# A change to a kernel

A Trainium2 kernel in Tile. Each change is traced through the code before it is run; then its result is given, and at the end why.

## The inputs

The reference program's inputs, by name, type and shape:

~~~text
x: float32 [8, 1024, 512]
cond_1024: float32 [8, 512]
L0_cond_base_layer: float32 [512, 512]
L0_cond_w1: float32 [512, 512]
L0_cond_b1: float32 [512]
L0_cond_w2: float32 [512, 8192]
L0_cond_b2: float32 [8192]
L0_cond_ln_g: float32 [512]
L0_cond_ln_b: float32 [512]
L1_cond_weight: float32 [512, 512]
~~~

## The kernel

This version passes the check below.

~~~python
from contextlib import ExitStack
import concourse.bass as bass
import concourse.tile as tile
from concourse import mybir
from concourse._compat import with_exitstack
F32 = mybir.dt.float32
F32R = mybir.dt.float32r
AF = mybir.ActivationFunctionType
ALU = mybir.AluOpType
AX = mybir.AxisListType
PSUM = bass.MemoryType.PSUM
P = 128
NB = 8
NT = 1024
D = 512
KC = D // P
HT = 512
NHALF = NT // HT
HD = D // 2
LN_EPS = 1e-5
D_EPS = 1e-8
SCALE = float(1.0 / D ** 0.5)
NFILL = 4
WARM = 12
@with_exitstack
def cond_resid_kernel(ctx: ExitStack, tc: tile.TileContext, small, cond, condrows, consts,
                      weight, w1, baseT, base, b2rows, w2, x, out):
    nc = tc.nc
    def mm(*args, **kw):
        tc.keep_in_program_order(nc.tensor.matmul(*args, **kw))
    def turn(*args):
        tc.keep_in_program_order(nc.tensor.transpose(*args))
    pin = tc.keep_in_program_order
    class InOrder:
        on = True
        def __init__(self, engine):
            self.engine = engine
        def __getattr__(self, op):
            f = getattr(self.engine, op)
            return lambda *a, **kw: pin(f(*a, **kw)) if InOrder.on else f(*a, **kw)
    ve, se, sy = InOrder(nc.vector), InOrder(nc.scalar), InOrder(nc.sync)
    ppool = ctx.enter_context(tc.tile_pool(name="ppool", bufs=2))
    big = ctx.enter_context(tc.tile_pool(name="big", bufs=9))
    dram = ctx.enter_context(tc.tile_pool(name="dram", bufs=1, space=bass.MemoryType.DRAM))
    acc = ctx.enter_context(tc.tile_pool(name="acc", bufs=4, space=PSUM))
    making = ctx.enter_context(ExitStack())
    cp = making.enter_context(tc.tile_pool(name="cp", bufs=1))
    npool = making.enter_context(tc.tile_pool(name="npool", bufs=2))
    setup = ctx.enter_context(ExitStack())
    misc = setup.enter_context(tc.tile_pool(name="misc", bufs=2, space=PSUM))
    xps = setup.enter_context(tc.tile_pool(name="xps", bufs=1, space=PSUM))
    sp = setup.enter_context(tc.tile_pool(name="sp", bufs=1))
    def big_tile(name, dtype=F32):
        return big.tile([P, KC, D], dtype, tag="big", name=name)
    w_sb = cp.tile([P, KC, D], F32, name="w_sb")
    b_raw = big_tile("b_raw")
    sm = cp.tile([P, 44 + P], F32, name="sm")
    scr = big_tile("scr")
    cnd, ae, xab, drow = scr[:NB, 0, :], scr[:NB, 1, :], scr[:, 2, :], scr[:, 3, :]
    sy.dma_start(sm, small)
    sy.dma_start(cnd, cond)
    for at in (slice(0, 2), slice(2, 4)):
        sy.dma_start(w_sb[:, at, :], weight[:, at, :])
        sy.dma_start(b_raw[:, at, :], baseT[:, at, :])
    w1_sb = big_tile("w1_sb")
    sy.dma_start(w1_sb, w1)
    cst = cp.tile([P, consts.shape[1]], F32, name="cst")
    lng, lnb, b1 = sm[:, 0:4], sm[:, 4:8], sm[:, 8:12]
    condT = sm[:, 12:44].rearrange("p (k b) -> p k b", b=NB)
    ident = sm[:, 44:44 + P]
    neg_a, neg_t, neg_d, neg_u, upper = (cst[:, 2 * P + i:2 * P + i + 1] for i in range(5))
    onehot = cst[:, 2 * P + 5:2 * P + 5 + 2]
    mask = cst[:, 2 * P + 5 + NB:2 * P + 5 + NB + 4]
    zero = sp.tile([P, P], mybir.dt.bfloat16, name="zero")
    ve.memset(zero, 0.0)
    warm = misc.tile([P, D], F32, tag="misc", name="warm")
    def keep_warm(count):
        for _ in range(count):
            mm(warm.rearrange("p (a c) -> p a c", c=P), zero,
               zero.unsqueeze(1).to_broadcast([P, D // P, P]), start=True, stop=True)
    keep_warm(WARM)
    eps_d = cp.tile([P, 1], F32, name="eps_d")
    ve.memset(eps_d, D_EPS)
    eps_l = cp.tile([NB, 1], F32, name="eps_l")
    ve.memset(eps_l, LN_EPS)
    root = cp.tile([NB, 1], F32, name="root")
    se.activation(root, eps_l, AF.Sqrt)
    hT = sp.tile([P, KC, 2, 32], F32, name="hT")
    nc.gpsimd.memset(hT, 0.0)
    bh = cp.tile([P, KC, D], F32R, name="bh")
    bl = cp.tile([P, KC, D], F32R, name="bl")
    wsq = big_tile("wsq")
    ysT = cp.tile([P, KC, NB], F32, name="ysT")
    ysq = sp.tile([P, KC, 4, NB], F32, name="ysq")
    def right_tiles(name):
        h = npool.tile([P, 2, D], F32R, tag="nh", name=f"nh_{name}")
        l = npool.tile([P, 2, D], F32R, tag="nl", name=f"nl_{name}")
        return h, l
    right0 = [right_tiles(f"0_{j}") for j in range(2)]
    n0 = [tuple(t[:, k % 2, :] for t in right0[k // 2]) for k in range(KC)]
    def round_yw(k):
        se.mul(n0[k][0], w_sb[:, k, :], ysT[:, k, 0:1])
    def rest_yw(k):
        h, l = n0[k]
        ve.scalar_tensor_tensor(l, w_sb[:, k, :], ysT[:, k, 0:1], h.bitcast(F32),
                                           ALU.mult, ALU.subtract)
    def twice_i(k):
        blk = b_raw[:, k, k * P:(k + 1) * P]
        ve.scalar_tensor_tensor(blk, ident, 2.0, blk, ALU.mult, ALU.add)
    def round_b(k, lo=0, hi=D, by=se.copy):
        (by(bh[:, k, lo:hi], b_raw[:, k, lo:hi]))
    def rest_b(k):
        ve.tensor_sub(bl[:, k, :], b_raw[:, k, :], bh[:, k, :].bitcast(F32))
    def square_w(k):
        se.activation(wsq[:, k, :], w_sb[:, k, :], AF.Square)
    def newton_rsqrt(v, sd, shape, name):
        r = sp.tile(shape, F32, name=f"r_{name}")
        ve.reciprocal(r, sd)
        t = sp.tile(shape, F32, name=f"t_{name}")
        ve.tensor_mul(t, r, r)
        ve.tensor_mul(t, t, v)
        ve.tensor_scalar(t, t, -0.5, 1.5, ALU.mult, ALU.add)
        return r, t
    ve.tensor_scalar_mul(ysT, condT, SCALE)
    st = sp.tile([NB, 6], F32, name="st")
    ve.bn_stats(st, cnd)
    mv = sp.tile([NB, 2], F32, name="mv")
    ve.bn_aggr(mv, st)
    sd = sp.tile([NB, 1], F32, name="sd")
    se.activation(sd, mv[:, 1:2], AF.Sqrt, bias=eps_l)
    round_yw(0)
    ve_l = sp.tile([NB, 1], F32, name="ve_l")
    ve.tensor_scalar(ve_l, mv[:, 1:2], 1.0, LN_EPS, ALU.mult, ALU.add)
    r, t = newton_rsqrt(ve_l, sd, [NB, 1], "l")
    rstd = sp.tile([NB, 1], F32, name="rstd")
    ve.tensor_mul(rstd, r, t)
    ve.tensor_scalar(ae, cnd, mv[:, 0:1], rstd, ALU.subtract, ALU.mult)
    round_yw(1)
    twice_i(0)
    round_b(0, 0, P, ve.tensor_copy)
    round_b(0, P, D)
    twice_i(1)
    round_b(1)
    rest_yw(0)
    rest_b(0)
    rest_yw(1)
    rest_b(1)
    for k in range(KC):
        square_w(k)
    ysr = ysT.unsqueeze(2).to_broadcast([P, KC, 4, NB])
    ve.tensor_mul(ysq, ysr, ysr)
    def base_mms(ps, c, k, nhl, last):
        h, l = nhl
        for i, (s, m) in enumerate(((bh, h), (bh, l), (bl, h))):
            mm(ps, s[:, k, c * P:(c + 1) * P], m, start=(k == 0 and i == 0),
               stop=(last and k == KC - 1 and i == 2))
    pg = [acc.tile([P, D], F32, tag="acc", name=f"pg_{c}") for c in range(KC)]
    def first_base(k, cs=range(KC)):
        for c in cs:
            base_mms(pg[c], c, k, n0[k], True)
    q = {0: big_tile("q_0")}
    def keep_first(cs):
        for c in cs:
            se.copy(q[0][:, c, :], pg[c])
    def tmp_tile(name, shape=(P, D), dtype=F32):
        t = npool.tile([P, 2, D], dtype, tag="n", name=name, bufs=4)
        return t[:, 0, :]
    class RowsProduct:
        def __init__(self, lhsT, rhs, name):
            self.pq = misc.tile([P, D], F32, tag="misc", name=f"pq_{name}")
            for j in range(KC):
                mm(self.pq[32 * j:32 * j + 32, :], lhsT[:, j].rearrange("p m b -> p (m b)"),
                   rhs[:, j, :], start=True, stop=True)
            self.name = name
        def keep(self):
            self.q = tmp_tile(f"q_{self.name}")
            se.copy(self.q, self.pq)
        def turn(self):
            self.pt = misc.tile([P, KC, P], F32, tag="misc", name=f"pt_{self.name}")
            for o in range(KC):
                turn(self.pt[:, o, :], self.q[:, o * P:(o + 1) * P], ident)
        def sums(self):
            s = sp.tile([P, KC, NB], F32, name=f"s_{self.name}")
            for o in range(KC):
                ve.tensor_reduce(
                    s[:, o, :], self.pt[:, o, :].rearrange("p (j m b) -> p m b j", j=KC, m=4)[:, 0],
                    AX.X, ALU.add)
            return s
    pa = misc.tile([P, KC, NB], F32, tag="misc", name="pa")
    for k in range(KC):
        turn(pa[:, k, :], ae[:, k * P:(k + 1) * P], ident[:NB, :NB])
    keep_warm(5)
    for i, (s, m) in enumerate(((bh, n0[0][0]), (bh, n0[0][1]), (bl, n0[0][0]))):
        for c in range(KC):
            mm(pg[c], s[:, 0, c * P:(c + 1) * P], m, start=(i == 0), stop=False)
    aeT = sp.tile([P, KC, 4, NB], F32, name="aeT")
    ve.tensor_mul(aeT, pa.unsqueeze(2).to_broadcast([P, KC, 4, NB]),
                  lng.unsqueeze(2).unsqueeze(3).to_broadcast([P, KC, 4, NB]))
    ve.tensor_add(aeT, aeT, lnb.unsqueeze(2).unsqueeze(3).to_broadcast([P, KC, 4, NB]))
    round_yw(2)
    twice_i(2)
    round_b(2)
    twice_i(3)
    round_yw(3)
    rest_yw(2)
    rest_b(2)
    first_base(1, (0, 1))
    rv = RowsProduct(ysq, wsq, "v")
    rv.keep()
    round_b(3)
    first_base(1, (2, 3))
    rv.turn()
    rest_yw(3)
    rz = RowsProduct(aeT, w1_sb, "z")
    v = rv.sums()
    sv = sp.tile([P, KC, NB], F32, name="sv")
    se.activation(sv, v, AF.Sqrt, bias=eps_d)
    rz.keep()
    se.activation(root, root, AF.Gelu)
    ve.tensor_scalar(v, v, 1.0, D_EPS, ALU.mult, ALU.add)
    r, t = newton_rsqrt(v, sv, [P, KC, NB], "d")
    dT = tmp_tile("dT").rearrange("p (k m b) -> p k m b", k=KC, m=16)
    ve.tensor_mul(dT, r.unsqueeze(2).to_broadcast([P, KC, 16, NB]),
                  t.unsqueeze(2).to_broadcast([P, KC, 16, NB]))
    rest_b(3)
    first_base(2, (0, 1))
    rz.turn()
    z = rz.sums()
    ve.tensor_add(z, z, b1.unsqueeze(2).to_broadcast([P, KC, NB]))
    for r in range(2):
        se.activation(
            hT[:, :, r, :].rearrange("p k (u m b) -> p k u m b", u=2, m=2)[:, :, :, r],
            z.unsqueeze(2).to_broadcast([P, KC, 2, NB]), AF.Gelu)
    first_base(2, (2,))
    pdr = misc.tile([P, D], F32, tag="misc", name="pdr")
    for o in range(KC):
        turn(pdr[:, o * P:(o + 1) * P], dT[:, o].rearrange("p m b -> p (m b)"), ident)
    work = ppool.tile([P, KC, D], F32R, tag="pl", name="work")
    turns = [0]
    def work_tile():
        turns[0] += 1
        return work[:, turns[0] % KC, :]
    dh = work_tile()
    se.copy(dh, pdr)
    ve.tensor_copy(drow, pdr)
    d_out = dram.tile([NB, D], F32, name="d_out")
    nc.gpsimd.dma_start(d_out, drow[:NB, :])
    dst = sp.tile([P, D], F32R, name="dst")
    sel = sp.tile([P, 2, P], F32R, name="sel")
    onesb = sp.tile([P, 2, P], F32R, name="onesb")
    d_all = {}
    def bcast_d(b):
        pd = misc.tile([P, D], F32, tag="misc", name=f"pd_{b}")
        mm(pd, onesb[:, b, :], dst, start=True, stop=True)
        d_all[b] = pd
    def load_d(b):
        t = npool.tile([P, 2, D], F32, tag="d", name=f"d_{b}", bufs=1)
        for i in range(2):
            d_all[b + i] = t[:, i, :]
            nc.gpsimd.dma_start(t[:, i, :], d_out[b + i:b + i + 1, :].to_broadcast([P, D]))
    def n_half(b, j):
        n = npool.tile([P, 2, D], F32, tag="n", name=f"n_{b}_{j}", bufs=4)
        for kk in range(2):
            k = 2 * j + kk
            ve.scalar_tensor_tensor(n[:, kk, :], w_sb[:, k, :], ysT[:, k, b:b + 1],
                                           d_all[b], ALU.mult, ALU.mult)
        blk = n.rearrange("p k (c i) -> p (k c) i", i=P)[:, 2 * j:2 * j + 6:5, :]
        ve.tensor_add(blk, blk, ident.unsqueeze(1).to_broadcast([P, 2, P]))
        return n
    def round_right(n, name, wide=True):
        h, l = right_tiles(name)
        ats = (slice(0, 2),) if wide else (0, 1)
        for at in ats:
            se.copy(h[:, at, :], n[:, at, :])
        def rest():
            for at in ats:
                ve.tensor_sub(l[:, at, :], n[:, at, :], h[:, at, :].bitcast(F32))
            return h, l
        return rest
    def split_right(n, name):
        return round_right(n, name)()
    left = {1: (bh[:, 0:2, 0:HD], bl[:, 0:2, 0:HD]),
            2: (bh[:, 2:4, 0:HD], bl[:, 2:4, 0:HD]),
            4: (bh[:, 2:4, HD:D], bl[:, 2:4, HD:D])}
    sraw = {}
    a11, a21 = b_raw[:, 0:2, 0:HD], b_raw[:, 0:2, HD:D]
    a12, a22 = b_raw[:, 2:4, 0:HD], b_raw[:, 2:4, HD:D]
    def left_raw(i):
        if i == 5:
            sraw["s"] = big_tile("sraw").rearrange("p k (u i) -> p k u i", u=2)
        s1, s2, s3, s4 = (sraw["s"][:, u] for u in range(4))
        s, x, y, op = {5: (s1, a21, a22, ve.tensor_add), 6: (s2, s1, a11, ve.tensor_sub),
                       3: (s4, a12, s2, ve.tensor_sub), 7: (s3, a11, a21, ve.tensor_sub)}[i]
        op(s, x, y)
        h = cp.tile([P, 2, HD], F32R, name=f"sh_{i}")
        se.copy(h, s)
        sraw[i] = s, h
    def left_rest(i):
        s, h = sraw[i]
        l = cp.tile([P, 2, HD], F32R, name=f"sl_{i}")
        ve.tensor_sub(l, s, h.bitcast(F32))
        left[i] = h, l
    px = [xps.tile([P, D], F32, name=f"px_{h}") for h in range(2)]
    todo = [(h, r, k) for h in (1, 0) for r in range(2) for k in range(KC)]
    rows = ppool.tile([P, KC, D], F32, tag="ph", name="rows")
    crow, b2r = rows[:, 0, :], rows[:, 1:3, :]
    def w2_group():
        h, r, k = todo.pop(0)
        t = big_tile(f"w2_{h}_{r}_{k}")
        sy.dma_start(t, w2[h, r, k])
        if len(todo) == 15:
            sy.dma_start(cst, consts)
        if len(todo) == 8:
            sy.dma_start(crow, condrows)
            sy.dma_start(b2r, b2rows)
        for j in range(4):
            mm(px[h][32 * j:32 * j + 32, :], hT[:, k, r, :], t[:, j, :],
               start=(r == 0 and k == 0), stop=(r == 1 and k == KC - 1))
    def with_bias(h):
        ve.tensor_add(xab, px[h], b2r[:, h, :])
        return xab
    def split(src):
        hi, s = work_tile(), work_tile()
        se.copy(hi, src)
        ve.scalar_tensor_tensor(s, hi.bitcast(F32), neg_u, src, ALU.mult, ALU.add)
        return s
    kept = {}
    def stack(srcs, neg, name, g):
        ps = misc.tile([P, D], F32, tag="misc", name=f"ps_{name}{g}")
        for i, src in enumerate(srcs):
            mm(ps, sel[:, g, :], src, start=(i == 0), stop=(i == len(srcs) - 1))
        hi = work_tile()
        se.copy(hi, ps)
        def rest():
            s = sp.tile([P, D], F32R, name=f"st_{name}{g}")
            ve.scalar_tensor_tensor(s, hi.bitcast(F32), neg, ps, ALU.mult, ALU.add)
            kept[name, g] = dram.tile([P, D], F32R, name=f"kept_{name}{g}")
            nc.gpsimd.dma_start(kept[name, g], s)
            return s
        return rest
    def rank_t():
        xb = with_bias(1)
        by = tmp_tile("by")
        ve.scalar_tensor_tensor(by, crow, SCALE, xb, ALU.mult, ALU.mult)
        hi, s = work_tile(), work_tile()
        se.copy(hi, by)
        yield
        ve.scalar_tensor_tensor(s, hi.bitcast(F32), neg_u, by, ALU.mult, ALU.add)
        by = s.bitcast(F32)
        yield
        pb = misc.tile([P, KC, P], F32, tag="misc", name="pb")
        for k in range(KC):
            turn(pb[:, k, :], by[:, k * P:(k + 1) * P], ident)
        byT = work_tile().rearrange("p (k c) -> p k c", k=KC)
        se.copy(byT, pb)
        yield
        pt = misc.tile([P, D], F32, tag="misc", name="pt_t")
        for k in range(KC):
            for i, w in enumerate((wh, wl)):
                mm(pt, byT[:, k, :], w[:, k, :], start=(k == 0 and i == 0),
                   stop=(k == KC - 1 and i == 1))
        t = tmp_tile("t")
        ve.tensor_mul(t, pt, drow)
        ve.scalar_tensor_tensor(t, xb, upper, t, ALU.mult, ALU.add)
        th, tl = work_tile(), work_tile()
        se.copy(th, t)
        yield
        ve.tensor_sub(tl, t, th.bitcast(F32))
        yield
        for g in range(2):
            done = stack((th, tl), neg_t, "t", g)
            yield
            stt[g] = done()
            yield
    def times_d(b, c):
        ve.tensor_mul(q[b][:, c, :], q[b][:, c, :], d_all[b])
    def add_base():
        blk = q[0].rearrange("p k (c i) -> p (k c) i", i=P)[:, 0:16:5, :]
        ve.scalar_tensor_tensor(blk, ident.unsqueeze(1).to_broadcast([P, KC, P]), 2.0, blk,
                                ALU.mult, ALU.add)
        nc.gpsimd.dma_start(q[0], base, accum_op=ALU.add)
    def round_w(k):
        se.copy(wh[:, k, :], w_sb[:, k, :])
    def rest_w(k):
        ve.tensor_sub(wl[:, k, :], w_sb[:, k, :], wh[:, k, :].bitcast(F32))
    tm = {}
    def mask_t():
        tm[0] = sp.tile([P, D], F32R, name="tm_0")
        ve.tensor_scalar_mul(tm[0], stt[0].bitcast(F32), mask[:, 0:1])
    def rank_first(c):
        ps = misc.tile([P, D], F32, tag="misc", name=f"pr_0_{c}")
        mm(ps, sa[0][:, c * P:(c + 1) * P], tm[0], start=True, stop=True)
        ve.tensor_add(q[0][:, c, :], ps, q[0][:, c, :])
    fold = {}
    def load_rank(b):
        for name in ("a", "t"):
            g, i = divmod(b, 4)
            fold[name, b] = npool.tile([P, D], F32R, tag=f"f{name}", name=f"f{name}_{b}", bufs=2)
            for c in range(KC):
                nc.gpsimd.dma_start(fold[name, b][32 * c:32 * c + 32, :],
                                    kept[name, g][32 * i:32 * i + 32, :])
    def rank_term(b):
        ps = [acc.tile([P, D], F32, tag="acc", name=f"pr_{b}_{c}") for c in range(KC)]
        for c in range(KC):
            at = slice(32 * c, 32 * c + 32)
            mm(ps[c], fold["a", b][at, c * P:(c + 1) * P], fold["t", b][at, :],
               start=True, stop=True)
        for c in range(KC):
            ve.tensor_add(q[b][:, c, :], ps[c], q[b][:, c, :])
    class Base:
        def __init__(self, b):
            self.b, self.n, self.at, self.ps = b, [], 0, {}
        def add(self, hl):
            self.n += [(hl[0][:, kk, :], hl[1][:, kk, :]) for kk in range(2)]
        def units(self, count):
            if not self.at:
                q[self.b] = big_tile(f"q_{self.b}")
            for _ in range(count):
                j, c, kk = self.at // 8, self.at // 2 % KC, self.at % 2
                k = 2 * j + kk
                if k == 0:
                    self.ps[c] = acc.tile([P, D], F32, tag="acc", name=f"pq_{self.b}_{c}")
                base_mms(self.ps[c], c, k, self.n[k], True)
                if k == KC - 1:
                    se.copy(q[self.b][:, c, :], self.ps[c])
                self.at += 1
    class Pair:
        ORDER = (1, 2, 5, 6, 3, 7, 4)
        def __init__(self, b):
            self.b = b
            self.todo = [(p, s) for p in self.ORDER for s in range(2)]
            self.n, self.rest, self.right, self.bank = {}, {}, {}, {}
        def sums(self, p):
            n, b = self.n, self.b
            if p == 1:
                return n["t"]
            if p == 2:
                return n["21"]
            if p == 3:
                return n["22"]
            if p == 5:
                r, a, c = n["t"], n["12"], n["t"]
            elif p == 6:
                r, a, c = n["t"], n["22"], n["t"]
            elif p == 7:
                r, a, c = n["12"], n["22"], n["12"]
            else:
                r, a, c = n["21"], n["21"], n["t"]
            ve.tensor_sub(r, a, c)
            return r
        def make_n(self, p):
            if p in (1, 2, 5, 6):
                key, i, j = {1: ("t", 0, 0), 2: ("21", 0, 1), 5: ("12", 1, 0), 6: ("22", 1, 1)}[p]
                self.n[key] = n_half(self.b + i, j)
        def round(self, p):
            self.rest[p] = round_right(self.sums(p), f"{self.b}_p{p}")
        def finish(self, p):
            self.right[p] = self.rest[p]()
        def early(self, p):
            InOrder.on = True
            self.make_n(p)
            InOrder.on = False
        def prepare(self, p):
            self.round(p)
            self.finish(p)
        def product(self, p, s, bank, first):
            (lh, ll), (rh, rl) = left[p], self.right[p]
            at = slice(s * P, (s + 1) * P)
            for kk in range(2):
                for i, (a, m) in enumerate(((lh, rh), (lh, rl), (ll, rh))):
                    mm(bank, a[:, kk, at], m[:, kk, :], start=(first and kk == 0 and i == 0),
                       stop=(kk == 1 and i == 2), skip_group_check=not first)
        def unit(self):
            p, s = self.todo.pop(0)
            b, w, z = self.b, ("w", s), ("z", s)
            key = w if p in (1, 6, 7, 4) else z
            first = p in (1, 5, 2)
            if first:
                self.bank[key] = acc.tile([P, D], F32, tag="acc", name=f"pp_{b}_{p}_{s}")
            if (p, s) in ((1, 0), (6, 0)):
                i = b + (p == 6)
                q[i] = big_tile(f"q_{i}")
            bank = self.bank[key]
            self.product(p, s, bank, first)
            c11, c21 = q[b][:, s, :], q[b][:, 2 + s, :]
            c12, c22 = (q[b + 1][:, s, :], q[b + 1][:, 2 + s, :]) if b + 1 in q else (None, None)
            if p == 1:
                se.copy(c11, bank)
            elif p == 5:
                se.copy(c21, bank)
            elif p == 6:
                se.copy(c12, bank)
            elif p == 3:
                ve.tensor_add(c12, bank, c12)
            elif p == 7:
                se.copy(c22, bank)
                ve.tensor_add(c22, c22, c21)
            elif p == 2:
                ve.tensor_add(c11, bank, c11)
            else:
                se.copy(c21, bank)
        def units(self, count):
            for _ in range(count):
                self.unit()
    ph, pl = {}, {}
    def p_tiles(b):
        ph[b] = ppool.tile([P, KC, D], F32R, tag="ph", name=f"ph_{b}")
        pl[b] = ppool.tile([P, KC, D], F32R, tag="pl", name=f"pl_{b}")
    def split_p(b, j, part=None):
        at = slice(2 * j, 2 * j + 2)
        if part != 1:
            se.copy(ph[b][:, at, :], q[b][:, at, :])
        if part != 0:
            ve.tensor_sub(pl[b][:, at, :], q[b][:, at, :], ph[b][:, at, :].bitcast(F32))
    xs = {}
    raw = {}
    def load_x(b, h):
        raw[b, h] = big_tile(f"x_{b}_{h}")
        sy.dma_start(raw[b, h], x[b, h])
    def split_x(b, j, part=None):
        t = raw[b, j // 2][:, :, (j % 2) * 2 * P:(j % 2 + 1) * 2 * P]
        if part != 1:
            xs[b, j] = big.tile([P, 2, KC, 2 * P], F32R, tag="big", name=f"xs_{b}_{j}")
            se.copy(xs[b, j][:, 0], t)
        if part != 0:
            hi, lo = xs[b, j][:, 0], xs[b, j][:, 1]
            if b == 0 and j:
                se.mul(lo, hi.bitcast(F32), -1.0)
                nc.gpsimd.dma_start(lo, x[b, j // 2][:, :, (j % 2) * 2 * P:(j % 2 + 1) * 2 * P],
                                    accum_op=ALU.add)
            else:
                ve.tensor_sub(lo, t, hi.bitcast(F32))
    stt, sa = [None, None], [None, None]
    wh = ppool.tile([P, KC, D], F32R, tag="ph", name="wh")
    wl = ppool.tile([P, KC, D], F32R, tag="pl", name="wl")
    for k in range(2):
        round_w(k)
    rest_w(0)
    first_base(2, (3,))
    w2_group()
    nc.gpsimd.tensor_copy(onesb, onehot.unsqueeze(2).to_broadcast([P, 2, P]))
    nc.gpsimd.tensor_copy(sel, cst[:, 0:2 * P].rearrange("p (g c) -> p g c", g=2))
    ve.scalar_tensor_tensor(dst, dh.bitcast(F32), neg_d, drow, ALU.mult, ALU.add)
    rest_w(1)
    load_d(2)
    first_base(3, (0,))
    bcast_d(1)
    bcast_d(0)
    first_base(3, (1, 2, 3))
    base1, n1 = Base(1), {}
    def round1(j):
        n1[j] = round_right(n1[j], f"1_{j}", False)
    n1[0] = n_half(1, 0)
    round1(0)
    n1[1] = n_half(1, 1)
    keep_first((0, 1))
    round1(1)
    keep_first((2, 3))
    base1.add(n1[0]())
    for c in range(2):
        times_d(0, c)
    base1.add(n1[1]())
    for c in range(2, KC):
        times_d(0, c)
    w2_group()
    w2_group()
    for k in range(2, KC):
        round_w(k)
    base1.units(4)
    for k in range(2, KC):
        rest_w(k)
    two = Pair(2)
    two.make_n(1)
    w2_group()
    w2_group()
    base1.units(4)
    two.round(1)
    two.make_n(2)
    two.finish(1)
    left_raw(5)
    left_raw(6)
    w2_group()
    w2_group()
    base1.units(6)
    two.round(2)
    left_rest(5)
    left_raw(7)
    left_raw(3)
    w2_group()
    steps = rank_t()
    next(steps)
    left_rest(6)
    w2_group()
    next(steps)
    left_rest(7)
    base1.units(2)
    two.finish(2)
    two.unit()
    left_rest(3)
    w2_group()
    next(steps)
    two.make_n(5)
    two.round(5)
    w2_group()
    two.unit()
    next(steps)
    add_base()
    two.finish(5)
    next(steps)
    two.units(2)
    w2_group()
    next(steps)
    w2_group()
    next(steps)
    mask_t()
    two.unit()
    two.make_n(6)
    next(steps)
    two.round(6)
    w2_group()
    w2_group()
    next(steps)
    two.unit()
    two.finish(6)
    w2_group()
    load_x(0, 0)
    xa = (split(with_bias(0)),)
    two.round(3)
    two.units(2)
    done = stack(xa, neg_a, "a", 0)
    sa[0] = done()
    two.finish(3)
    two.round(7)
    two.unit()
    p_tiles(0)
    rank_first(0)
    rank_first(1)
    two.unit()
    split_p(0, 0, 0)
    rank_first(2)
    rank_first(3)
    split_p(0, 0, 1)
    split_p(0, 1)
    two.finish(7)
    split_x(0, 0)
    two.units(2)
    two.round(4)
    sa[1] = stack(xa, neg_a, "a", 1)()
    two.finish(4)
    split_x(0, 1)
    two.units(2)
    InOrder.on = False
    setup.close()
    po = ctx.enter_context(tc.tile_pool(name="po", bufs=4, space=PSUM))
    pools = {"o": making.enter_context(tc.tile_pool(name="opool", bufs=4))}
    def main(b, t):
        s = xs[b, t // 2]
        at = slice((t % 2) * P, (t % 2 + 1) * P)
        ps = po.tile([P, D], F32, tag="po", name=f"po_{b}_{t}")
        for c in range(KC):
            for i, (u, m) in enumerate(((0, ph[b]), (0, pl[b]), (1, ph[b]))):
                mm(ps, s[:, u, c, at], m[:, c, :],
                   start=(c == 0 and i == 0), stop=(c == KC - 1 and i == 2))
        o = pools["o"].tile([P, D], F32, tag="o", name=f"o_{b}_{t}")
        se.copy(o, ps)
        nc.scalar.dma_start(out[b, t * P:(t + 1) * P, :], o)
    class Seven:
        ORDER = (1, 5, 6, 2, 7, 3, 4)
        def __init__(self, b):
            self.b, self.left = b, {}
        def make_sums(self):
            b, late = self.b, pools["late"]
            t = late.tile([P, 4, 2, HD], F32R, tag="tl", name=f"tl_{b}", bufs=2)
            h = late.tile([P, 4, 2, HD], F32R, tag="th", name=f"th_{b}", bufs=2)
            raws = late.tile([P, 4, 2, HD], F32, tag="sums", name=f"traw_{b}", bufs=1)
            t1, t2, t3, t4 = (raws[:, i] for i in range(4))
            b11, b12 = q[b][:, 0:2, 0:HD], q[b][:, 0:2, HD:D]
            b21, b22 = q[b][:, 2:4, 0:HD], q[b][:, 2:4, HD:D]
            for o, x, y in ((t1, b12, b11), (t2, b22, t1), (t3, b22, b12), (t4, b21, t2)):
                ve.tensor_sub(o, x, y)
            for i in range(0, 4, 2):
                at = slice(i, i + 2)
                se.copy(h[:, at], raws[:, at])
                ve.tensor_sub(t[:, at], raws[:, at], h[:, at].bitcast(F32))
            self.right = {5: (h[:, 0], t[:, 0]), 6: (h[:, 1], t[:, 1]), 7: (h[:, 2], t[:, 2]),
                          4: (h[:, 3], t[:, 3])}
        def make_right(self):
            b = self.b
            p_tiles(b)
            for rows, cols in ((slice(0, 4), slice(0, HD)), (slice(2, 4), slice(HD, D))):
                se.copy(ph[b][:, rows, cols], q[b][:, rows, cols])
                ve.tensor_sub(pl[b][:, rows, cols], q[b][:, rows, cols],
                              ph[b][:, rows, cols].bitcast(F32))
            for p, rows, cols in ((1, slice(0, 2), slice(0, HD)), (2, slice(2, 4), slice(0, HD)),
                                  (3, slice(2, 4), slice(HD, D))):
                self.right[p] = ph[b][:, rows, cols], pl[b][:, rows, cols]
        def make_left(self, g):
            b, late = self.b, pools["late"]
            top, low = (raw[b, g][:, :, 2 * P * i:2 * P * (i + 1)] for i in range(2))
            a11, a12, a21, a22 = top[:, 0:2], top[:, 2:4], low[:, 0:2], low[:, 2:4]
            s = late.tile([P, 4, 2, 2 * P], F32R, tag="sl", name=f"sl_{b}_{g}", bufs=2)
            h = late.tile([P, 4, 2, 2 * P], F32R, tag="sh", name=f"sh_{b}_{g}", bufs=2)
            x = late.tile([P, 2, 2, 2 * P], F32R, tag="x22", name=f"x22_{b}_{g}", bufs=2)
            xa = big.tile([P, 2, KC, 2 * P], F32R, tag="big", name=f"xa_{b}_{g}")
            raws = late.tile([P, 4, 2, 2 * P], F32, tag="sums", name=f"sraw_{b}_{g}", bufs=1)
            s1, s2, s3, s4 = (raws[:, i] for i in range(4))
            self.left[g] = {5: (h[:, 0], s[:, 0]), 6: (h[:, 1], s[:, 1]), 7: (h[:, 2], s[:, 2]),
                            3: (h[:, 3], s[:, 3]), 4: (x[:, 0], x[:, 1]),
                            1: (xa[:, 0, 0:2], xa[:, 1, 0:2]), 2: (xa[:, 0, 2:4], xa[:, 1, 2:4])}
            def rest(two):
                ve.tensor_sub(s[:, two], raws[:, two], h[:, two].bitcast(F32))
            se.copy(xa[:, 0], top)
            se.copy(x[:, 0], a22)
            ve.tensor_add(s1, a21, a22)
            ve.tensor_sub(s2, s1, a11)
            yield
            se.copy(h[:, 0:2], raws[:, 0:2])
            ve.tensor_sub(s3, a11, a21)
            ve.tensor_sub(s4, a12, s2)
            yield
            se.copy(h[:, 2:4], raws[:, 2:4])
            ve.tensor_sub(xa[:, 1], top, xa[:, 0].bitcast(F32))
            yield
            rest(slice(0, 2))
            yield
            ve.tensor_sub(x[:, 1], a22, x[:, 0].bitcast(F32))
            yield
            rest(slice(2, 4))
            yield
        def product(self, g, p, banks, first):
            (lh, ll), (rh, rl) = self.left[g][p], self.right[p]
            for m in range(2):
                bank, at = (banks[0], m) if len(banks) == 1 else (banks[m], 0)
                for kk in range(2):
                    for i, (a, r) in enumerate(((lh, rh), (lh, rl), (ll, rh))):
                        mm(bank[:, at, :], a[:, kk, m * P:(m + 1) * P], r[:, kk, :],
                           start=(first and at == 0 and kk == 0 and i == 0),
                           stop=(kk == 1 and i == 2), skip_group_check=True)
        def part(self, g, steps=(), last=False):
            b, bank, steps = self.b, {}, iter(steps)
            o1, o2 = (pools["late"].tile([P, 2, D], F32, tag="o2", name=f"o{i}_{b}_{g}", bufs=3)
                      for i in range(2))
            for p in self.ORDER:
                key = {5: "z", 3: "z", 2: "v"}.get(p, "w")
                first = p in (1, 5, 2)
                if first:
                    pool, tag = (po, "po") if key == "z" else (acc, "acc")
                    bank[key] = [pool.tile([P, 2, HD], F32, tag=tag, name=f"s{key}{i}_{b}_{g}")
                                 for i in range(2 if key == "w" and last else 1)]
                self.product(g, p, bank[key], first)
                o, cols = {1: (o1, slice(0, HD)), 2: (o1, slice(0, HD)), 3: (o1, slice(HD, D)),
                           6: (o1, slice(HD, D)), 4: (o2, slice(0, HD)), 5: (o2, slice(HD, D)),
                           7: (o2, slice(HD, D))}[p]
                for m, u in enumerate(bank[key]):
                    u, to = (u, slice(0, 2)) if len(bank[key]) == 1 else (u[:, 0:1], slice(m, m + 1))
                    if p in (2, 3, 7):
                        ve.tensor_add(o[:, to, cols], u, o[:, to, cols])
                    else:
                        se.copy(o[:, to, cols], u)
                    if last and p in (2, 3, 7, 4):
                        self.store(se if p == 4 else sy, o, g, int(p in (4, 7)), to, cols)
                    elif p in (3, 4):
                        self.store(se, o, g, int(p == 4), to, slice(0, D))
                next(steps, None)
        def store(self, queue, o, g, half, ms, cols):
            at = g * HT + 2 * P * half
            queue.dma_start(
                out[self.b, at + P * ms.start:at + P * ms.stop, cols].rearrange("(m p) d -> p m d", p=P),
                o[:, ms, cols])
    def late_pools():
        making.close()
        pools["o"] = ctx.enter_context(tc.tile_pool(name="opool2", bufs=4))
        pools["late"] = ctx.enter_context(tc.tile_pool(name="late", bufs=1))
    NTT = NT // P
    after = {}
    def at(b, t, f, *args):
        after.setdefault((b, t), []).append((f, args))
    def new_pair(b):
        pairs[b] = Pair(b)
    pairs = {}
    place = lambda i: divmod(i, NTT)
    for b in range(1, 4):
        first = (b - 1) * NTT
        at(*place(max(0, 3 * b - 7)), load_rank, b)
        at(*place(3 * b - 1), rank_term, b)
        for j in range(2):
            at(*place(first + 3 + j), split_p, b, j)
    for b, spots in ((4, [11 + 3 * n // 4 for n in range(14)]), (6, [24 + 2 * n // 3 for n in range(14)])):
        first, end = spots[0], spots[-1] + 1
        at(*place(first - 9), load_d, b)
        at(*place(first - 6), new_pair, b)
        for n, p in enumerate(Pair.ORDER):
            spot = spots[2 * n]
            at(*place(spot - 5), lambda b=b, p=p: pairs[b].early(p))
            at(*place(spot - 2), lambda b=b, p=p: pairs[b].prepare(p))
        for spot in spots:
            at(*place(spot), lambda b=b: pairs[b].unit())
        at(*place(first + 2), load_rank, b)
        at(*place(first + 4), load_rank, b + 1)
        at(*place(end), rank_term, b)
        at(*place(end + 1), rank_term, b + 1)
    for b, spot in ((4, 27), (5, 33)):
        for j in range(2):
            at(*place(spot + j), split_p, b, j)
    sevens = [Seven(NB - 2), Seven(NB - 1)]
    def all_left(i, g):
        for _ in sevens[i].make_left(g):
            pass
    at(*place(36), late_pools)
    at(*place(38), sevens[0].make_sums)
    at(*place(41), sevens[0].make_right)
    at(*place(42), load_x, NB - 2, 0)
    at(*place(42), sevens[1].make_sums)
    at(*place(43), all_left, 0, 0)
    at(*place(46), load_x, NB - 2, 1)
    TILES = (NB - 2) * NTT
    for i in range(TILES):
        b, t = divmod(i, NTT)
        if t == 0 and i + NTT < TILES:
            p_tiles(b + 1)
        main(b, t)
        if t % 4 == 0 and i + 4 < TILES:
            load_x(*divmod(i // 4 + 1, NHALF))
        if t % 2 == 0 and i + 4 < TILES:
            split_x(*divmod(i // 2 + 2, NTT // 2))
        for f, args in after.get((b, t), ()):
            f(*args)
    InOrder.on = True
    load_x(NB - 1, 0)
    sevens[0].part(0, sevens[0].make_left(1))
    load_x(NB - 1, 1)
    sevens[1].make_right()
    sevens[0].part(1, sevens[1].make_left(0))
    sevens[1].part(0, sevens[1].make_left(1))
    sevens[1].part(1, last=True)
def kernel(**inputs):
    import numpy as np
    import concourse.bacc as bacc
    import concourse.tile as tile_
    from concourse.bass_utils import run_bass_kernel_spmd as run
    a = {k: np.asarray(v) for k, v in inputs.items()}
    f32 = np.float32
    def chunks(m):
        return np.ascontiguousarray(m.reshape(KC, P, -1).transpose(1, 0, 2))
    def cols(v):
        return v.reshape(KC, P).T
    cond = a["cond_1024"]
    small = np.concatenate(
        [cols(a["L0_cond_ln_g"]), cols(a["L0_cond_ln_b"]), cols(a["L0_cond_b1"]),
         cond.reshape(NB, KC, P).transpose(2, 1, 0).reshape(P, KC * NB),
         np.eye(P, dtype=f32)], axis=1)
    b2 = a["L0_cond_b2"].reshape(2, D, 4, 2)
    b2rows = np.zeros((4, 4, NB, 2, D), f32)
    b2rows[:, :2] = b2rows[:, 2:] = b2.transpose(2, 3, 0, 1)[:, :, None]
    b2rows = b2rows.reshape(P, 2, D)
    row = np.arange(P)
    rb, rm, rj = row % 8, (row // 8) % 4, row // 32
    rank = 2 * rj + rm % 2
    col = np.arange(P)
    ci, cs, cr = col // 32, (col // 8) % 4, col % 8
    consts = np.zeros((P, 2 * P + 5 + NB + 4), f32)
    for g in range(2):
        consts[:, g * P:(1 + g) * P] = ((rank[:, None] == cr[None])
                                        & (rb[:, None] == 4 * g + ci[None]))
    consts[:, 2 * P] = np.where(cs % 2 == 1, -1.0, 0.0)
    consts[:, 2 * P + 1] = np.where(cs >= 2, -1.0, 0.0)
    consts[:, 2 * P + 2] = np.where(row // 8 == 1, -1.0, 0.0)
    consts[:, 2 * P + 3] = np.where(rm >= 2, -1.0, 0.0)
    consts[:, 2 * P + 4] = rm < 2
    consts[:, 2 * P + 5:2 * P + 5 + NB] = (row[:, None] < 16) & (rb[:, None] == np.arange(NB)[None])
    consts[:, 2 * P + 5 + NB:] = row[:, None] // 32 == np.arange(4)[None]
    arrays = {
        "small": np.ascontiguousarray(small),
        "cond": np.ascontiguousarray(cond),
        "condrows": np.ascontiguousarray(np.broadcast_to(cond, (16, NB, D)).reshape(P, D)),
        "consts": consts,
        "weight": chunks(a["L1_cond_weight"]),
        "w1": chunks(a["L0_cond_w1"]),
        "baseT": chunks(a["L0_cond_base_layer"].T),
        "base": chunks(a["L0_cond_base_layer"]),
        "b2rows": b2rows,
        "w2": np.ascontiguousarray(
            a["L0_cond_w2"].reshape(KC, P, 2, D, 4, 2).transpose(2, 5, 0, 1, 4, 3)),
        "x": np.ascontiguousarray(
            a["x"].reshape(NB, NHALF, HT, KC, P).transpose(0, 1, 4, 3, 2)),
    }
    nc = bacc.Bacc("TRN2", target_bir_lowering=False, num_devices=1)
    args = [nc.dram_tensor(f"in_{n}", v.shape, mybir.dt.from_np(v.dtype), kind="ExternalInput").ap()
            for n, v in arrays.items()]
    o = nc.dram_tensor("out", (NB, NT, D), F32, kind="ExternalOutput").ap()
    with tile_.TileContext(nc) as tc:
        cond_resid_kernel(tc, *args, o)
    r = run(nc, [{f"in_{n}": v for n, v in arrays.items()}], core_ids=[0])
    return r.results[0]["out"]
~~~

## The check

Each version is built for the chip and then run in the instruction-level simulator with its race detector on. The run must end, and the outputs must be finite and agree with the reference within bounds. A version can fail by a data race, a semaphore race, a deadlock, NaN or inf, wrong values, a read of memory that it has not written, or a refusal by the build. The simulator fills memory that was never written with NaN and refuses most reads of bytes that still belong to an earlier tile. Tile gives a tile its slot at its first write; tiles of one tag take their slots in the order in which the code first writes them, while other ready work may be reordered; a deadlock over slots is found when the kernel is built.

## Change 1, to the kernel above

~~~diff
--- before.py
+++ after.py
@@ -93,8 +93,8 @@
     ysT = cp.tile([P, KC, NB], F32, name="ysT")
     ysq = sp.tile([P, KC, 4, NB], F32, name="ysq")
     def right_tiles(name):
-        h = npool.tile([P, 2, D], F32R, tag="nh", name=f"nh_{name}")
-        l = npool.tile([P, 2, D], F32R, tag="nl", name=f"nl_{name}")
+        h = npool.tile([P, 2, D], F32R, tag="nh", name=f"nh_{name}", bufs=3)
+        l = npool.tile([P, 2, D], F32R, tag="nl", name=f"nl_{name}", bufs=3)
         return h, l
     right0 = [right_tiles(f"0_{j}") for j in range(2)]
     n0 = [tuple(t[:, k % 2, :] for t in right0[k // 2]) for k in range(KC)]
@@ -387,26 +387,40 @@
     def mask_t():
         tm[0] = sp.tile([P, D], F32R, name="tm_0")
         ve.tensor_scalar_mul(tm[0], stt[0].bitcast(F32), mask[:, 0:1])
-    def rank_first(c):
-        ps = misc.tile([P, D], F32, tag="misc", name=f"pr_0_{c}")
-        mm(ps, sa[0][:, c * P:(c + 1) * P], tm[0], start=True, stop=True)
-        ve.tensor_add(q[0][:, c, :], ps, q[0][:, c, :])
-    fold = {}
+    def seed(b, c, ps):
+        se.copy(ps, q[b][:, c, :])
+    def take(b, c, ps):
+        se.copy(ph[b][:, c, :], ps)
+        ve.tensor_sub(pl[b][:, c, :], ps, ph[b][:, c, :].bitcast(F32))
+    def onto(ps, a, t):
+        mm(ps, a, t, start=False, stop=True, skip_group_check=True)
+    def rank_first(c, ps):
+        onto(ps, sa[0][:, c * P:(c + 1) * P], tm[0])
+    fold, pools = {}, {}
     def load_rank(b):
         for name in ("a", "t"):
             g, i = divmod(b, 4)
-            fold[name, b] = npool.tile([P, D], F32R, tag=f"f{name}", name=f"f{name}_{b}", bufs=2)
+            fold[name, b] = pools["fold"].tile([P, D], F32R, tag=f"f{name}", name=f"f{name}_{b}", bufs=2)
             for c in range(KC):
                 nc.gpsimd.dma_start(fold[name, b][32 * c:32 * c + 32, :],
                                     kept[name, g][32 * i:32 * i + 32, :])
-    def rank_term(b):
+    def rank_term(b, take_p=False):
         ps = [acc.tile([P, D], F32, tag="acc", name=f"pr_{b}_{c}") for c in range(KC)]
+        if take_p:
+            for c in range(KC):
+                seed(b, c, ps[c])
         for c in range(KC):
             at = slice(32 * c, 32 * c + 32)
-            mm(ps[c], fold["a", b][at, c * P:(c + 1) * P], fold["t", b][at, :],
-               start=True, stop=True)
+            a, t = fold["a", b][at, c * P:(c + 1) * P], fold["t", b][at, :]
+            if take_p:
+                onto(ps[c], a, t)
+            else:
+                mm(ps[c], a, t, start=True, stop=True)
         for c in range(KC):
-            ve.tensor_add(q[b][:, c, :], ps[c], q[b][:, c, :])
+            if take_p:
+                take(b, c, ps[c])
+            else:
+                ve.tensor_add(q[b][:, c, :], ps[c], q[b][:, c, :])
     class Base:
         def __init__(self, b):
             self.b, self.n, self.at, self.ps = b, [], 0, {}
@@ -470,7 +484,7 @@
                 for i, (a, m) in enumerate(((lh, rh), (lh, rl), (ll, rh))):
                     mm(bank, a[:, kk, at], m[:, kk, :], start=(first and kk == 0 and i == 0),
                        stop=(kk == 1 and i == 2), skip_group_check=not first)
-        def unit(self):
+        def unit(self, hold=None):
             p, s = self.todo.pop(0)
             b, w, z = self.b, ("w", s), ("z", s)
             key = w if p in (1, 6, 7, 4) else z
@@ -490,11 +504,16 @@
                 se.copy(c21, bank)
             elif p == 6:
                 se.copy(c12, bank)
+            elif p == 3 and hold is not None:
+                hold.append(lambda: ve.tensor_add(c12, bank, c12))
             elif p == 3:
                 ve.tensor_add(c12, bank, c12)
             elif p == 7:
                 se.copy(c22, bank)
-                ve.tensor_add(c22, c22, c21)
+                if hold is not None:
+                    hold.append(lambda: ve.tensor_add(c22, c22, c21))
+                else:
+                    ve.tensor_add(c22, c22, c21)
             elif p == 2:
                 ve.tensor_add(c11, bank, c11)
             else:
@@ -576,83 +595,90 @@
     base1.units(4)
     two.round(1)
     two.make_n(2)
+    two.round(2)
+    left_raw(5)
     two.finish(1)
-    left_raw(5)
     left_raw(6)
-    w2_group()
-    w2_group()
-    base1.units(6)
-    two.round(2)
     left_rest(5)
     left_raw(7)
     left_raw(3)
+    left_rest(6)
+    add_base()
+    w2_group()
+    w2_group()
+    base1.units(6)
     w2_group()
     steps = rank_t()
     next(steps)
-    left_rest(6)
+    left_rest(7)
     w2_group()
     next(steps)
-    left_rest(7)
     base1.units(2)
+    left_rest(3)
     two.finish(2)
     two.unit()
-    left_rest(3)
+    two.make_n(5)
     w2_group()
     next(steps)
-    two.make_n(5)
     two.round(5)
+    two.finish(5)
     w2_group()
     two.unit()
     next(steps)
-    add_base()
-    two.finish(5)
+    two.make_n(6)
     next(steps)
     two.units(2)
     w2_group()
     next(steps)
+    two.round(6)
     w2_group()
     next(steps)
     mask_t()
     two.unit()
-    two.make_n(6)
+    two.finish(6)
     next(steps)
-    two.round(6)
-    w2_group()
-    w2_group()
+    w2_group()
+    w2_group()
+    two.round(3)
     next(steps)
+    bank = [px[1], misc.tile([P, D], F32, tag="misc", name="pr_0_1")]
+    p_tiles(0)
+    for c in range(2):
+        seed(0, c, bank[c])
     two.unit()
-    two.finish(6)
+    two.finish(3)
     w2_group()
     load_x(0, 0)
     xa = (split(with_bias(0)),)
-    two.round(3)
     two.units(2)
     done = stack(xa, neg_a, "a", 0)
+    bank.append(px[0])
+    seed(0, 2, bank[2])
+    two.round(7)
     sa[0] = done()
-    two.finish(3)
-    two.round(7)
-    two.unit()
-    p_tiles(0)
-    rank_first(0)
-    rank_first(1)
-    two.unit()
-    split_p(0, 0, 0)
-    rank_first(2)
-    rank_first(3)
-    split_p(0, 0, 1)
-    split_p(0, 1)
+    bank.append(misc.tile([P, D], F32, tag="misc", name="pr_0_3"))
+    seed(0, 3, bank[3])
     two.finish(7)
+    held = []
+    two.unit(held)
+    for c in range(KC):
+        rank_first(c, bank[c])
+        take(0, c, bank[c])
     split_x(0, 0)
-    two.units(2)
+    two.unit(held)
+    two.unit(held)
+    two.unit(held)
+    sa[1] = stack(xa, neg_a, "a", 1)()
     two.round(4)
-    sa[1] = stack(xa, neg_a, "a", 1)()
     two.finish(4)
+    for f in held:
+        f()
     split_x(0, 1)
-    two.units(2)
     InOrder.on = False
     setup.close()
     po = ctx.enter_context(tc.tile_pool(name="po", bufs=4, space=PSUM))
-    pools = {"o": making.enter_context(tc.tile_pool(name="opool", bufs=4))}
+    pools["fold"] = making.enter_context(tc.tile_pool(name="folds", bufs=2))
+    pools["o"] = making.enter_context(tc.tile_pool(name="opool", bufs=4))
     def main(b, t):
         s = xs[b, t // 2]
         at = slice((t % 2) * P, (t % 2 + 1) * P)
@@ -779,12 +805,13 @@
         pairs[b] = Pair(b)
     pairs = {}
     place = lambda i: divmod(i, NTT)
-    for b in range(1, 4):
-        first = (b - 1) * NTT
-        at(*place(max(0, 3 * b - 7)), load_rank, b)
-        at(*place(3 * b - 1), rank_term, b)
-        for j in range(2):
-            at(*place(first + 3 + j), split_p, b, j)
+    at(*place(1), two.unit)
+    at(*place(2), two.unit)
+    for b, load, spot in ((1, 0, 3), (3, 1, 6), (2, 4, 9)):
+        at(*place(load), load_rank, b)
+        at(*place(spot), rank_term, b, b < 3)
+    for j in range(2):
+        at(*place(19 + j), split_p, 3, j)
     for b, spots in ((4, [11 + 3 * n // 4 for n in range(14)]), (6, [24 + 2 * n // 3 for n in range(14)])):
         first, end = spots[0], spots[-1] + 1
         at(*place(first - 9), load_d, b)
~~~

### Trace

**Step 1. The hunks.**
1. `right_tiles`: tags `nh` and `nl` get `bufs=3` instead of the pool's 2.
2. `seed`, `take`, `onto` are new: a ScalarE copy into PSUM, an accumulating matmul onto it, and a split of PSUM into `ph`/`pl`. `rank_first` takes a bank; folds move to `pools["fold"]`; `rank_term` gains `take_p`.
3. `Pair.unit(hold)` can defer the adds of products 3 and 7.
4. The straight-line schedule is reordered: `round(2)`, `left_*`, `add_base`, `make_n(5)`, `make_n(6)`, the rounds. Image 0 uses `px[1]`, `px[0]` and two `misc` tiles as seeded banks. The last two units of `two` leave this section.
5. Pool `folds` opens after `setup.close()`.
6. `after`: units at places 1 and 2, new load and rank spots for images 1, 3 and 2, and `split_p` for 3 at places 19 and 20.

**Step 2. Tags `nh`/`nl` with three slots.**
First writes in order: 0_0, 0_1, 1_0, 1_1, p1, p2, p5, p6, p3, p7, p4. Does each find a slot whose readers are already issued?
- p2 needs 1_0. `base1` has done 4+4 units by then, and `self.at // 8` gives j=0 for exactly those, so it is free.
- p5 needs 1_1, whose last reader is in `base1.units(2)`, earlier.
- p6 needs p1: both units of 1 precede `round(6)`.
- p3 needs p2, read by `two.units(2)` before. p7 needs p5: (5,1) is issued before `round(7)`. p4 needs p6, also done.

These tags do not block.

**Step 3. Unit count and deferred adds.**
Units in the straight line: (1,0); (1,1); (2,0),(2,1); (5,0); (5,1); (6,0),(6,1); (3,0); (3,1),(7,0),(7,1). That is 12, and places 1 and 2 run (4,0) and (4,1), which makes 14. `for f in held` runs before (4,s) overwrites `c21`, so product 7's add still reads product 5's value. Each lambda closes over its own call's `bank`, `c12`, `c22`, `c21`. Nothing wrong here.

**Step 4. Seeded accumulation.**
The Trainium skill's PSUM page says ScalarE writes do not touch the written bits, and a matmul without `first_mm` adds only where the bit is set; a nonzero seed therefore needs bits left set by an earlier matmul. Are they set?
- `px[h]` was written by four 32-partition outputs over 512 columns, so all quadrants and columns are set.
- The two `misc` slots last held `ps_t0`, `ps_t1` or `ps_a0`, each a full [128, 512] matmul group.
- The `acc` slots taken by `rank_term(1, True)` last held `Pair` banks of 128 partitions and 512 columns. For image 2, `pr_3_c` is again full-size.

Bits are set everywhere a seed lands, and the output dtype is fp32, legal for a ScalarE write to PSUM.

**Step 5. Tag `n`, four slots.**
`make_n` runs earlier now, so who holds `n` slots? Both helpers use it: `tmp_tile` has `tag="n", name=name, bufs=4`, and `n_half` has `tag="n", name=f"n_{b}_{j}", bufs=4`. The diff does not raise this count.

First writes in the new order: `q_v`, `q_z`, `dT`, `n_1_0`, `n_1_1`, n["t"] (`make_n(1)`), n["21"] (`make_n(2)`), `by`, n["12"] (`make_n(5)`), `t` of `rank_t`, n["22"] (`make_n(6)`).

Early trips: `q_v`, `q_z`, `dT`, `n_1_0` fill four slots. `n_1_1`, n["t"] and n["21"] replace `q_v`, `q_z` and `dT`, whose readers are earlier. `by` replaces `n_1_0`, read for the last time by `base1.add(n1[0]())`. n["12"] replaces `n_1_1`, likewise finished. So far no wait is on later work.

**Step 6. Which `next` is which.**
`rank_t` yields: #1 after `se.copy(hi, by)`; #2 after the residual of `by`; #3 after `byT`; #4 after `t = tmp_tile("t")`, its two writes and `se.copy(th, t)`; #5 after `ve.tensor_sub(tl, t, th.bitcast(F32))`.

The new order is #1, `left_rest(7)`, #2, `base1.units(2)`, ..., `two.make_n(5)`, #3, `round(5)`, `finish(5)`, unit, #4, `two.make_n(6)`, #5. Before the change, `make_n(6)` came after `mask_t()`, behind #7.

**Step 7. Live tiles at `make_n(6)`.**
- `by`: last read in #2, so its slot goes to `t` in #4.
- n["t"]: `sums(5)` writes it in place, `sums(6)` reads it as `c`, and `sums(4)` reads it again. Live until `round(4)`.
- n["21"]: `sums(4)` uses `r, a, c = n["21"], n["21"], n["t"]`. Live until `round(4)`.
- n["12"]: `sums(7)` uses `r, a, c = n["12"], n["22"], n["12"]`. Live until `round(7)`.
- `t`: still to be read by the `tensor_sub` into `tl` in #5.

Four live tiles hold four slots, and n["22"] is a fifth. Could any of the four be released without later work? `round(4)` and `round(7)` lie far behind, and they need n["22"] or its successors. The only near release is `t`, through the `tensor_sub` of #5.

**Step 8. Can that `tensor_sub` go ahead of `make_n(6)`?**
Both are calls on `ve`, and `InOrder.on` is still True: `early` is called only from the main loop, and the line `InOrder.on = False` comes later in this section. So both are passed to `tc.keep_in_program_order`. The first instruction of `n_half(3, 1)` is `ve.scalar_tensor_tensor(n[:, kk, :], ...)`, the first write of the new tile, which must wait for a slot. The `tensor_sub` that would release the slot is pinned behind it on the same engine. Each waits for the other, with no alternative schedule. Rotation or a free pool makes no difference, because all four slots are held.

**Step 9. Remaining places.**
`load_rank(1)` at place 0 runs after `pools["fold"]` exists. `p_tiles(0)` precedes the first `take`. `rank_term(1)` at place 3 needs the `w` banks, which the units of places 1 and 2 finish. `split_p` for 3 at 19 and 20 precedes `main(3, 0)` at 24, after `rank_term(3)` at 6. Nothing there is met earlier than step 8.

**Step 10. Weighing.**
The seeds look sound, and the deferred adds keep their order. The blocked slot of tag `n` is certain on every schedule and is met when the kernel is built: five tiles would be live in four slots, and the release is pinned behind the write that needs it. The forecast is a deadlock over slots found by the build.

Verdict before the run: it deadlocks (chance of passing: 4 in 100).

### Result

The version deadlocked.

~~~text
DeadlockException: Deadlock detected!
Tile d_4_865 (needed by I-866, InstDMACopy from kernel.py::260) is waiting for a slot of tag 'd' of pool 'npool' (bufs=1); all of that tag's slots are held by d_2_305.
Tile n_3_1_564 (needed by I-565, InstTensorScalarPtr from kernel.py::40) is waiting for a slot of tag 'n' of pool 'npool' (bufs=4); all of that tag's slots are held by n_2_0_383, n_2_1_416, n_3_0_516, t_560.
If the tiles on a line above must be live at the same time, raise bufs= for their tag or give some of them another tag.
  line 918, in kernel: with tile_.TileContext(nc) as tc:
~~~

## Trying a fix

Steps 7 and 8 found this fault. The message's `n_3_1_564` is the tile of `two.make_n(6)`; its holders `n_2_0_383`, `n_2_1_416`, `n_3_0_516` and `t_560` are the four listed there. The read that frees `t_560` must be issued first. The `d_4_865` line follows from it.

~~~diff
--- before.py
+++ after.py
@@ -626,6 +626,6 @@
     two.unit()
     next(steps)
+    next(steps)
     two.make_n(6)
-    next(steps)
     two.units(2)
     w2_group()
~~~

The fifth `next(steps)` now issues the `tensor_sub` into `tl`, the last read of `t`, before `n_3_1` asks for its slot; `round(6)` still comes later. Finishing `n_3_1` also lets `d_2` end, so `d_4` gets its slot. Counts and space totals do not change. What remains is a fault the deadlock hid, in the seeded banks or the deferred adds; a recount of the tags `nh`, `acc`, `misc` and `ppool` finds no blocked slot. Chance of passing: 83 in 100.

The patched version passed the check.

The pass confirms that the first write of `n_3_1` no longer waits on a release pinned behind it, and that the check finds no second fault behind the deadlock; the patched version was not run on a chip. The patch cures the fault for the check. It gives up only one step of the earlier placement of `two.make_n(6)`, which still comes before `mask_t()`. Raising `bufs` of tag `n` to 5 alone is no other place to mend: a fifth slot costs 4,096 bytes a partition, and the pools here leave less than that of the about 208 KiB.

## Why change 1 failed

The deciding rule comes from the check's text and the code: a tile takes its slot at its first write, and instructions pinned on one engine keep their order, so when all slots of the tag are held and the read that frees one is pinned on the same engine, that read has to be issued before that write. The kernel at the top was protected because it calls `two.make_n(6)` after `mask_t()`, two `next(steps)` beyond the last read of `t`.

On a chip. The build stops while the instructions are being ordered, so no program exists and nothing reaches a chip.

The trace in hindsight. Step 8 decided it, on the live count of step 7, and both hold. Step 7 ends two lives slightly early, since `finish(4)` and `finish(7)` still read `n["21"]` and `n["12"]` after `round(4)` and `round(7)`, which leaves the count as it is.

The trace did not mention the second waiting tile, `d_4`, behind `d_2`. The pass of the patched version settles for the check the doubts closed in steps 2 to 4, on three slots for `nh` and `nl`, the deferred adds and the seeded banks, since that version keeps those lines.

To carry over. When a reorder moves a tile's first write earlier, or a releasing read later, among instructions pinned in order on one engine, count the live tiles of its tag there. Where they already hold every slot, check that the read releasing one does not wait, through the pinned order, behind that write.
